# A change to a kernel

A Trainium2 kernel in raw Bass. Each change is traced through the code before it is run; then its result is given, and at the end why.

## The inputs

From the reference program:

~~~python
kernel_name = 'mk_vit_tower_d2_tok_img1024_r4_e839d7'
~~~

The reference program's inputs, by name, type and shape:

~~~text
x: float32 [16, 3, 96, 96]
L0_tok_ln1_w: float32 [768]
L0_tok_ln1_b: float32 [768]
L0_tok_lin_w: float32 [768, 256]
L0_tok_lin_b: float32 [256]
L0_tok_ln2_w: float32 [256]
L0_tok_ln2_b: float32 [256]
L0_tok_pos_embedding: float32 [1, 37, 256]
L0_tok_cls_token: float32 [1, 1, 256]
L0_attn_Wq: float32 [256, 256]
L0_attn_bq: float32 [256]
L0_attn_Wkv: float32 [32, 256]
L0_attn_bkv: float32 [32]
L0_attn_Wo: float32 [256, 256]
L0_attn_bo: float32 [256]
L0_ffn_gate_w: float32 [256, 8]
L0_ffn_gate_bias: float32 [8]
L0_ffn_w_gate: float32 [8, 256, 128]
L0_ffn_w_up: float32 [8, 256, 128]
L0_ffn_w_down: float32 [8, 128, 256]
L0_ffn_sw_gate: float32 [256, 256]
L0_ffn_sw_up: float32 [256, 256]
L0_ffn_sw_down: float32 [256, 256]
L1_attn_Wq: float32 [256, 256]
L1_attn_bq: float32 [256]
L1_attn_Wk: float32 [256, 256]
L1_attn_Wv: float32 [256, 256]
L1_attn_bv: float32 [256]
L1_attn_Wo: float32 [256, 256]
L1_attn_bo: float32 [256]
L1_attn_lna_w: float32 [256]
L1_attn_lnc_w: float32 [16]
L1_attn_lnd_w: float32 [16]
L1_attn_Wlq: float32 [16, 16]
L1_attn_blq: float32 [16]
L1_attn_Wlk: float32 [16, 16]
L1_attn_blk: float32 [16]
L1_attn_Wlv: float32 [16, 16]
L1_attn_blv: float32 [16]
L1_attn_temp: float32 []
L1_attn_threshold: float32 []
L1_attn_factor: float32 []
L1_ffn_w_gate: float32 [768, 256]
L1_ffn_w_up: float32 [768, 256]
L1_ffn_w_down: float32 [256, 768]
~~~

## The kernel

This version passes the check below. Parts that the changes do not touch are left out, as marked.

~~~python
from contextlib import ExitStack
import concourse.bass as bass
from concourse import mybir
F32 = mybir.dt.float32
ALU = mybir.AluOpType
ACT = mybir.ActivationFunctionType
AX = mybir.AxisListType
P = 128
B = 16
NG = 6
T = NG * NG + 1
PS = 16
NC = 3
D = 256
KD = D // P
HD = 16
NH = 8
NT = B * T
TT = 5
LAST = NT - (TT - 1) * P
NP = TT * P
CB = B // 2
CH = CB * T
KW = NH * T
G3 = 3 * T
# ... lines 26 to 51 left out
KSCALE = HD ** -0.25
# ... lines 53 to 55 left out
N_ATTN_W = 6 + 1 + 6 + 1
def fills():
    f = []
    for t in range(TT):
        f.append((("ad", t), "act"))
# ... lines 61 to 92 stand in the diff
    f.append((("lgT",), "act"))
    for e in range(NX + 1):
        if e < NX:
            for c in range(2):
                f.append((("g", e, c), "act"))
                f.append((("u", e, c), "dve"))
        if 1 <= e <= NE or e == NX:
            for i in range(3):
                f.append((("d", min(e - 1, NE), i), "dve"))
    f.extend((("fw", n), "dve" if n % 2 else "act") for n in range(9))
    for i in range(3):
        f.append((("xT", 2, i), "dve" if i == 1 else "act"))
    us = range(2)
    f.extend((("nc", "q", 1, u), "dve") for u in us)
    f.extend((("nc", "k", 1, u), "act") for u in us)
    f.extend((("vt", u), "dve") for u in us)
    f.extend((("nv", 1, u), "act") for u in us)
    f.extend((("nc", "k", 2, u), "act") for u in us)
    f.extend((("vr", 0, j), "dve") for j in range(2))
    f.extend((("nv", 2, u), "act") for u in us)
    for a in (1, 2, 3):
        f.append((("fS", a, 0), "dve"))
        f.append((("fV", a), "act"))
        f.append((("fS", a, 1), "dve"))
        if a == 1:
            f.extend((("vr", 0, j), "dve") for j in range(2, 4))
            f.extend((("vr", 1, j), "dve") for j in range(4))
        else:
            f.extend((("out", a - 1, u), "act") for u in us)
        f.extend((("fPT", a, u), "act") for u in us)
        if a == 1:
            f.append((("nc", "k", 3, 0), "act"))
        if a == 3:
            f.append((("df",), "dve"))
        f.extend((("O", a, u), "dve") for u in us)
        if a == 1:
            f.append((("nc", "k", 3, 1), "act"))
        f.extend((("OT", a, u), "dve") for u in us)
        if a < 3:
            f.extend((("nc", "q", a + 1, u), "dve") for u in us)
        if a == 1:
            f.extend((("nv", 3, u), "act") for u in us)
    f.extend((("out", 3, u), "dve") for u in us)
    for i in range(3):
        f.append((("wo", 1, i), "dve"))
    for i in range(3):
        f.append((("xT", 3, i), "dve" if i == 1 else "act"))
    f.extend((("ga", o, c), "act") for o in range(FC) for c in range(2))
    for c in range(len(UC)):
        f.append((("up", c), "act"))
        if c == 0:
            f.append((("mx", 1), "dve"))
    f.extend((("mx", n), "dve") for n in (2, 3, 4))
# ... lines 146 to 155 left out
OWN, TWICE, THRICE = (2, 6, 9)
INTO_Q = (7, 10)
KEY_POWER = (1, 5, 8)
def build(nc, i, out):
    with ExitStack() as ctx:
        def sb(name, *shape):
            return ctx.enter_context(nc.sbuf_tensor(name, list(shape), F32))
        def sem(name):
            return ctx.enter_context(nc.semaphore(name))
# ... lines 165 to 199 left out
        raw = {n: cut(small, KD * D).rearrange("p (o i) -> p o i", o=KD) for n in ("q0", "o0")}
# ... lines 201 to 208 left out
        xT = sb("xT", P, KD, NP)
        att = sb("att", P, KD * NP)
        attT = att[:, :].rearrange("p (k t) -> p k t", k=KD)
        wT = {n: sb("wT_" + n, P, KD, D) for n in raw}
        composed = {"q": wT["q1"], 1: wT["k1"], 2: k_two, 3: k_three}
        wkvT = sb("wkvT", P, KD, 2, HD)
# ... lines 215 to 219 left out
        bq8 = sb("bq8", 2 * NH, NH, HD)
        bqh = sb("bqh", P, 2 * NH)
        bv_row = sb("bv_row", P, HD)
        vb = sb("vb", G3, 6, HD)
# ... lines 224 to 261 left out
        ident = sb("ident", P, P)
        ones = sb("ones", P, P)
        head_of = sb("head_of", P, NH)
        slot_of = sb("slot_of", G3, 3)
        mean_m = sb("mean_m", P, NH, HD)
        rep_i = sb("rep_i", HD, NH, HD)
        rep_c = sb("rep_c", HD, NH, HD)
# ... lines 269 to 274 left out
        wl = sb("wl", HD, 3, HD)
        wl8 = sb("wl8", HD, 3, NH, HD)
        blr = sb("blr", HD, 3)
        wlT = sb("wlT", P, 11, P)
        bl = sb("bl", P, 4)
        cst = sb("cst", P, 16)
# ... lines 281 to 285 left out
        c_bq1, c_bv1, c_lna = cols[:, 14:16], cols[:, 16:18], cols[:, 18:20]
        c_bk0 = cols[:, 20:21]
        c_lnc, c_lnd, c_temp, c_thr, c_fac = (cols[:, n:n + 1] for n in range(22, 27))
        c_hbq1 = cols[:, 28:30]
        q_w = sb("q_w", P, 3)
        k_w = sb("k_w", P, 3, NH)
# ... lines 292 to 300 left out
        first = sb("first", T, 2)
# ... lines 302 to 320 left out
        (patch_w_in, cols_in, attn_w_in, rows_in, pos_in, moe_in, ffn_in, out_stored) = (
            sem(n) for n in ("patch_w_in", "cols_in", "attn_w_in", "rows_in", "pos_in", "moe_in", "ffn_in",
# ... lines 323 to 329 left out
        values_in = sem("values_in")
# ... lines 331 to 353 left out
        wl8_ready = sem("wl8_ready")
# ... lines 355 to 362 left out
        silu_scaled = sem("silu_scaled")
        silu_on_grid = sem("silu_on_grid")
# ... lines 365 to 370 stand in the diff
            who, nth = NTH[key]
            eng.wait_ge(emptied_by[who], nth)
        def bank_of(key):
            return banks[FILL[key] % 8]
        def take(eng, key):
            filled(eng, key)
            return bank_of(key)
# ... lines 378 to 383 left out
        def _(sp):
# ... lines 385 to 395 left out
            for col, name in ((c_bq1, "L1_attn_bq"), (c_bv1, "L1_attn_bv"), (c_lna, "L1_attn_lna_w")):
# ... lines 397 to 399 left out
            sp.dma_start(bv_row[:, :], kv[HD:2 * HD].partition_broadcast(P)).then_inc(cols_in, 16)
            for col, v in ((c_bk0, kv[0:HD]), (c_lnc, i["L1_attn_lnc_w"]), (c_lnd, i["L1_attn_lnd_w"])):
                sp.dma_start(col, v.unsqueeze(0).to_broadcast([NH, HD]).unsqueeze(2)).then_inc(cols_in, 16)
# ... lines 403 to 408 left out
            for k in range(KD):
                rows = slice(k * P, (k + 1) * P)
                sp.dma_start(w_eg[:, k, :, :], i["L0_ffn_w_gate"][:, rows, :].rearrange("e p i -> p e i")).then_inc(moe_in, 16)
                sp.dma_start(w_eu[:, k, :, :], i["L0_ffn_w_up"][:, rows, :].rearrange("e p i -> p e i")).then_inc(moe_in, 16)
# ... lines 413 to 415 left out
            filled(sp, ("cst",))
            for n, name in enumerate(("w_gate", "w_up")):
                sp.dma_start(fraw[n].rearrange("p (o i) -> p o i", o=FC),
                             i["L1_ffn_" + name].rearrange("(o p) i -> p o i", p=P)).then_inc(ffn_in, 16)
            sp.dma_start(fraw[2].rearrange("p (o i) -> p o i", o=KD),
                         i["L1_ffn_w_down"].rearrange("(o p) i -> p o i", p=P)).then_inc(ffn_in, 16)
# ... lines 422 to 428 left out
        def _(pool):
            links = [0]
            def link(ins):
                links[0] += 1
                ins.then_inc(pool_chain, 1)
                pool.wait_ge(pool_chain, links[0])
# ... lines 435 to 477 left out
            pool.wait_ge(values_in, 1)
# ... lines 479 to 492 left out
            pool.wait_ge(scales_in_use, 1)
# ... lines 494 to 500 left out
            def spread(a, u, heads_):
                keys = keys_n[:, u, 0:CF].rearrange("p (m k) -> p m k", m=B)
                for n in heads_:
                    ins = pool.tensor_scalar(fkeys[a - 1][:, u, :, n, :], keys, k_w[:, a - 1, n:n + 1], 1.0, ALU.mult, ALU.mult)
# ... lines 505 to 519 left out
        def _(act):
            links = [0]
            def link(ins):
                links[0] += 1
                ins.then_inc(act_chain, 1)
                act.wait_ge(act_chain, links[0])
            def empty(ins):
                ins.then_inc(emptied_by["act"], 1)
# ... lines 528 to 530 left out
            for name, arg in (("q0", "L0_attn_Wq"), ("o0", "L0_attn_Wo"), ("q1", "L1_attn_Wq"),
                              ("k1", "L1_attn_Wk"), ("v1", "L1_attn_Wv"), ("o1", "L1_attn_Wo")):
                act.dma_start(raw[name], i[arg].rearrange("(o p) i -> p o i", p=P)).then_inc(attn_w_in, 16)
            act.dma_start(raw_kv[0:2 * HD, :], i["L0_attn_Wkv"]).then_inc(attn_w_in, 16)
            for n, name in enumerate(("lq", "lk", "lv")):
                act.dma_start(wl[:, n, :], i["L1_attn_W" + name]).then_inc(attn_w_in, 16)
                act.dma_start(blr[:, n:n + 1], i["L1_attn_b" + name].unsqueeze(1), allow_slow_non_contiguous=True).then_inc(attn_w_in, 16)
            act.dma_start(gate_w[:, :, :], i["L0_ffn_gate_w"].rearrange("(k p) e -> p k e", p=P)).then_inc(attn_w_in, 16)
            roots = [0]
            def inverse_root(rows, cols, scale=1.0, bias=eps_c):
                roots[0] += 1
                act.wait_ge(var_ready, roots[0])
                link(act.activation(var[0:rows, cols], mv[0:rows, cols, 1], ACT.Ln, scale=scale, bias=bias[0:rows, 0:1]))
                act.activation(rstd[0:rows, cols], var[0:rows, cols], ACT.Exp, scale=-0.5).then_inc(rstd_ready, 1)
            def root_of_tiles(j):
                inverse_root(P if j < 2 else LAST, slice(2 * j, min(2 * j + 2, TT)))
# ... lines 547 to 549 left out
            for t in range(TT):
                n = P if t < TT - 1 else LAST
                b = take(act, ("ad", t))
                empty(act.copy(addend[0:n, t, :], b[0:n, 0:D + 1]))
            act.wait_ge(cols_in, 16 * N_COLS)
            for g in range(2):
                for k in range(1, 6, 2):
# ... lines 557 to 572 stand in the diff
                    tiles = 2 if j < 2 else 1
                    for k in range(KD):
                        dst = xT[:, k, 2 * j * P:(2 * j + tiles) * P].rearrange("p (t c) -> p t c", c=P)
                        src = b[:, 0:tiles * D].rearrange("p (t k c) -> p t k c", k=KD, c=P)[:, :, k, :]
                        if scales is None:
                            ins = act.copy(dst, src)
                        else:
# ... lines 580 to 585 stand in the diff
                if g == 1:
                    emptied(act, ("bq",))
                    act.wait_ge(attn_cleared, 1)
                for x in range(min(3, 2 * NH - 3 * g)):
                    n = 3 * g + x
                    ins = act.activation(qT_bth[:, n], b[:, x * 4 * T:(x + 1) * 4 * T].rearrange("p (b t) -> p b t", b=4),
                                         ACT.Identity, bias=bqh[:, n:n + 1])
                empty(ins)
            def exps(u, j):
                emptied(act, ("S", u, j))
                v = probs[:, u, :, 2 * j:2 * j + 2, :]
                act.activation(v, v, ACT.Exp).then_inc(exp_done, 1)
            def probs_turned(u, t):
                b = take(act, ("PT", u, t))
                n = min(P, R - t * P)
                empty(act.copy(probsT[u][:, :, t * P:t * P + n], b[0:G3, 0:3 * P].rearrange("p (g r) -> p g r", g=3)[:, :, 0:n]))
            def heads_out(u, g):
                b = take(act, ("PV", u, g))
# ... lines 604 to 615 stand in the diff
                act.copy(cst[:, 6:10], b[:, 6:10])
                act.activation(cst[:, 11:13], b[:, 11:13], ACT.Identity, bias=bl[:, 1:2])
                act.copy(cst[:, 10:11], bl[:, 1:2])
# ... lines 619 to 635 stand in the diff
                heads_out(0, g)
            for t in range(0, RT, 2):
# ... lines 638 to 640 left out
            def weight_turned(n):
                w, j = n // 3, n % 3
                b = take(act, ("fw", n))
                if w < 2:
# ... lines 645 to 651 stand in the diff
                empty(act.copy(logits[:, c * NP // 2:(c + 1) * NP // 2], b[0:NE, 0:NP // 2]))
            b = take(act, ("lgT",))
# ... lines 654 to 667 left out
            act.wait_ge(scales_in_use, 1)
# ... lines 669 to 677 left out
            def keys_root(a, u):
                b = take(act, ("nv", a, u))
# ... lines 680 to 683 left out
                emptied(act, ("nv", a, u))
# ... lines 685 to 797 left out
        def _(dve):
            links = [0]
            def link(ins):
                links[0] += 1
                ins.then_inc(dve_chain, 1)
                dve.wait_ge(dve_chain, links[0])
# ... lines 804 to 809 left out
            def empty(ins):
                ins.then_inc(emptied_by["dve"], 1)
# ... lines 812 to 814 left out
            def variance_given(ins, between=None):
                roots[0] += 1
                ins.then_inc(var_ready, 1)
                if between:
                    between()
                dve.wait_ge(rstd_ready, roots[0])
            def make_table():
# ... lines 822 to 827 left out
                dve.tensor_copy(table[:, D:D + 1], first[:, 1:2])
                link(dve.scalar_tensor_tensor(out=table[:, 0:D], in0=r_ln2b[0:T, :], scalar=first[:, 1:2],
                                              in1=table[:, 0:D], op0=ALU.mult, op1=ALU.add))
                dve.tensor_copy(first[:, 0:1], ident[0:T, 0:1]).then_inc(table_ready, 1)
# ... lines 832 to 835 left out
            def layer_norm(n, stats, between=None, each=None):
# ... lines 837 to 841 left out
                variance_given(ins, between)
# ... lines 843 to 861 left out
            variance_given(ins, make_table)
# ... lines 863 to 870 left out
            dve.tensor_scalar(mean_m[:, :, :], head_of[:, :].unsqueeze(2).to_broadcast([P, NH, HD]), 1.0 / HD, None, ALU.mult)
            id16 = ident[0:HD, 0:HD].unsqueeze(1).to_broadcast([HD, NH, HD])
            dve.tensor_scalar(rep_i[:, :, :], id16, 0.0, None, ALU.add)
            dve.tensor_scalar(rep_c[:, :, :], id16, -1.0 / HD, None, ALU.add)
            dve.wait_ge(cols_in, 16 * N_COLS)
            for n in range(3):
                ins = dve.tensor_scalar(temps[:, 0, n:n + 1], c_temp, 0.005 * n, None, ALU.add)
            link(ins)
# ... lines 879 to 884 stand in the diff
                    empty(dve.tensor_scalar(patch_columns(k, g), patches_turned(b),
                                            c_ln1w[:, k:k + 1], c_ln1b[:, k:k + 1], ALU.mult, ALU.add))
            dve.wait_ge(rows_in, 16 * 5)
# ... lines 888 to 893 stand in the diff
                cs = slice(ts.start, ts.stop)
                v = h[0:n, cs, :]
                empty(dve.tensor_tensor(v, b[0:n, 0:len(ts) * D].rearrange("p (t n) -> p t n", t=len(ts)),
                                        r_lin[0:n, :].unsqueeze(1).to_broadcast([n, len(ts), D]), ALU.add))
                emptied(dve, ("y", j))
                for t in ts:
                    ins = dve.bn_stats(st[0:n, t, :], h[0:n, t, :])
# ... lines 901 to 907 stand in the diff
                    ins = dve.tensor_scalar(h[0:n, t, :], h[0:n, t, :], mv[0:n, t, 0:1], masked[0:n, t:t + 1],
                                            ALU.subtract, ALU.mult)
                link(ins)
                link(dve.tensor_tensor(v, v, r_ln2w[0:n, :].unsqueeze(1).to_broadcast([n, len(ts), D]), ALU.mult))
# ... lines 912 to 926 stand in the diff
            link(dve.tensor_tensor(temps[:, 0, :], temps[:, 0, :], temps[:, 1, :], ALU.mult))
# ... lines 928 to 935 stand in the diff
            def add_projection(n):
                dve.wait_ge(xn_ready, TT * (1 if n == 0 else 3))
                dve.tensor_tensor(h[:, 0:TT - 1, :], h[:, 0:TT - 1, :],
                                  r_bo[n][:, :].unsqueeze(1).to_broadcast([P, TT - 1, D]), ALU.add)
# ... lines 940 to 951 left out
            def scores(u, j):
                b = take(dve, ("S", u, j))[:, 0:RT * 2 * T].rearrange("p (t s k) -> p t s k", t=RT, s=2)
                link(dve.tensor_reduce(row_max[:, u, j], b, AX.X, ALU.max))
                empty(dve.tensor_tensor(probs[:, u, :, 2 * j:2 * j + 2, :], b,
                                        row_max[:, u, j].unsqueeze(3).to_broadcast([P, RT, 2, T]), ALU.subtract))
            def row_sums(u, j):
                dve.wait_ge(exp_done, 4 * u + j + 1)
                link(dve.tensor_reduce(row_sum[:, u, j], probs[:, u, :, 2 * j:2 * j + 2, :], AX.X, ALU.add))
                dve.reciprocal(row_sum[:, u, j], row_sum[:, u, j]).then_inc(sums_ready, 1)
            def probs_turned(u, t):
                b = take(dve, ("PT", u, t))
                n = min(P, R - t * P)
                empty(dve.tensor_copy(probsT[u][:, :, t * P:t * P + n],
                                      b[0:G3, 0:3 * P].rearrange("p (g r) -> p g r", g=3)[:, :, 0:n]))
# ... lines 966 to 968 left out
            emptied(dve, ("bq",))
            for g in range(0, 6, 2):
                b = take(dve, ("q0", g))
# ... lines 972 to 997 stand in the diff
            def dequantise(w, step):
                v = fraw[w].rearrange("p (n k) -> p n k", k=BLK)
# ... lines 1000 to 1005 stand in the diff
                    link(dve.reciprocal(bi[:, w, :], bs[:, w, :]))
                elif step == 2:
# ... lines 1008 to 1021 left out
            def top2(values, rank, n):
                other = values.unsqueeze(2).to_broadcast([P, TT, n, n])
                own = values.unsqueeze(3).to_broadcast([P, TT, n, n])
# ... lines 1025 to 1027 left out
                link(dve.tensor_tensor(gb, gb, low[:, 0:n, 0:n].unsqueeze(1).to_broadcast([P, TT, n, n]), ALU.mult))
# ... lines 1029 to 1031 left out
            link(dve.tensor_tensor(sfc, sc[:, :, :], r_gb[:, :].unsqueeze(1).to_broadcast([P, TT, NE]), ALU.add))
# ... lines 1033 to 1035 left out
            link(dve.tensor_tensor(tmp.rearrange("p t (g j) -> p t g j", j=2), pair,
                                   grk.unsqueeze(3).to_broadcast([P, TT, 4, 2]), ALU.mult))
# ... lines 1038 to 1042 left out
            link(dve.tensor_tensor(route[:, :, :], route[:, :, :], den.unsqueeze(2).to_broadcast([P, TT, NE]), ALU.mult))
# ... lines 1044 to 1051 left out
            def add_expert(e):
                for j in range(3):
# ... lines 1054 to 1064 left out
                            ins = dve.tensor_tensor(v, src, v, ALU.add)
                    empty(ins)
                    if e == NE:
# ... lines 1068 to 1074 stand in the diff
                if 1 <= e <= NE or e == NX:
                    stats = add_expert(min(e - 1, NE))
                for w, step in DEQUANTISE[e]:
# ... lines 1078 to 1089 left out
            b = take(dve, ("xT", 2, 1))
            for k in range(KD):
                ins = dve.tensor_scalar(xT[:, k, 2 * P:4 * P].rearrange("p (t c) -> p t c", c=P),
# ... lines 1093 to 1099 left out
            def queries(a, u):
                b = take(dve, ("nc", "q", a, u))
                if a == 1:
                    dst = queries_n[:, u, TF:].rearrange("p (f b t) -> p f b t", f=KD, t=2 * TF)[:, :, :, 0:TF]
                    empty(dve.tensor_tensor(dst, b[:, 0:CF].rearrange("p (f b t) -> p f b t", f=KD, t=TF),
                                            c_q1.unsqueeze(2).unsqueeze(3).to_broadcast([P, KD, CB, TF]), ALU.add))
# ... lines 1106 to 1110 left out
            def keys_over_heads(a, u):
                lo = POOL_HEADS[a - 1]
                dve.tensor_tensor(fkeys[a - 1][:, u, :, lo:NH, :],
                                  keys_n[:, u, 0:CF].rearrange("p (m k) -> p m k", m=B).unsqueeze(2).to_broadcast([P, B, NH - lo, TF]),
                                  k_w[:, a - 1, lo:NH].unsqueeze(1).unsqueeze(3).to_broadcast([P, B, NH - lo, TF]),
                                  ALU.mult).then_inc(fkeys_spread_dve, 1)
            def values_spread(u, j):
                b = take(dve, ("vr", u, j))
                empty(dve.tensor_tensor(fvalsT[:, u, 4 * j:4 * j + 4, :].rearrange("p m (h d) -> p m h d", h=NH),
                                        b[:, :].rearrange("p (m h d) -> p m h d", m=4, h=NH),
                                        head_of[:, :].unsqueeze(1).unsqueeze(3).to_broadcast([P, 4, NH, HD]), ALU.mult))
# ... lines 1122 to 1355 left out
        def _(pe):
            at_fill = [0]
            def fill(key):
                n = FILL[key]
                assert n == at_fill[0], key
                at_fill[0] += 1
                if n >= 8:
                    emptied(pe, FILLS[n - 8][0])
                return banks[n % 8]
            def full(ins):
                ins.then_inc(bank_filled, 1)
            def keep_awake(b, n):
                for _ in range(n):
                    pe.matmul(b[:, 0:P], ones[:, :], ident[:, :], start=True, stop=True)
            def product(out_, pairs):
                for n, (a_, b_) in enumerate(pairs):
                    ins = pe.matmul(out_, a_, b_, start=(n == 0), stop=(n == len(pairs) - 1))
                return ins
            pe.wait_ge(consts_ready, N_CONSTS)
            sel = rsd_all[0:T, 0:NT]
            for t in range(TT):
                rows = P if t < TT - 1 else LAST
# ... lines 1378 to 1381 left out
                full(product(b[0:rows, 0:D + 1], [(sel[:, t * P:t * P + rows], table)]))
            pp = patches[0:96, :].rearrange("p (w k n) -> p w k n", w=NG, k=6)
            for g in range(2):
                for k in range(6):
# ... lines 1386 to 1390 left out
                        if g:
                            pe.wait_ge(patches_ready_pool, 1)
# ... lines 1393 to 1398 stand in the diff
                for k in range(6):
                    emptied(pe, ("xp", k, 1))
                for t in range(2 * j, min(2 * j + 2, TT)):
# ... lines 1402 to 1435 stand in the diff
                    if j == 0:
                        keep_awake(b, awake)
                    for t in range(2 * j, min(2 * j + 2, TT)):
                        pe.wait_ge(xn_ready, (ready - 1) * TT + t + 1)
                        for k in range(KD):
                            at_ = (t % 2) * D + k * P
                            ins = pe.transpose(b[:, at_:at_ + P], xn[:, t, k * P:(k + 1) * P], ident[:, :])
                    if (n, j) == (3, 2):
                        pe.wait_ge(mx_ready, 1)
                        ins = pe.transpose(b[:, D:D + P], mx[:, 0:1].to_broadcast([P, P]), ident[:, :])
                    full(ins)
            def columns(key, w, cols_):
# ... lines 1448 to 1454 stand in the diff
            def by_quadrant(b, at_, w, m=2 * HD):
                for k in range(KD):
                    for j in range(4):
                        ins = pe.matmul(b[32 * j:32 * j + m, at_:at_ + 4 * T].rearrange("p (u c) -> p u c", u=2),
# ... lines 1459 to 1462 left out
            full(by_quadrant(b, 0, lambda k: wkvT[:, k, :, :].rearrange("p n d -> p (n d)")))
            for g in range(6):
                b = fill(("q0", g))
                for x in range(min(3, 2 * NH - 3 * g)):
                    n = 3 * g + x
# ... lines 1468 to 1481 stand in the diff
                    for s in range(2):
                        for j in range(4):
                            rows = slice(32 * j, 32 * j + HD)
                            row = (2 * u + s) * R + t * P
                            ins = pe.matmul(bs_[j][:, (2 * t + s) * T:(2 * t + s + 1) * T],
                                            qT[rows, row:row + P],
                                            kT[rows, u, s * T:(s + 1) * T], start=True, stop=True)
                            if (t, s) == (RT - 1, 1):
                                full(ins)
            def probs_turned(u):
# ... lines 1492 to 1494 left out
                for t in range(RT):
                    b = fill(("PT", u, t))
                    for g in range(3):
                        ins = pe.transpose(b[0:G3, g * P:(g + 1) * P],
                                           probs[:, u, t, 3 * g:3 * g + 3, :].rearrange("p s k -> p (s k)"), ident[:, :])
                    full(ins)
            def attention_values(u):
# ... lines 1502 to 1505 left out
                for x in range(2):
                    b = fill(("PV", u, x))
                    for m in range(4):
                        g, s = divmod(4 * x + m, 3)
                        for h_ in range(2):
                            for q in range(4):
                                at_ = (2 * q + h_) * T
                                ins = pe.matmul(b[32 * q:32 * q + 32, m * 2 * T:(m + 1) * 2 * T].rearrange("p (i t) -> p i t", i=2),
                                                vals[0:G3, 3 * u + g, s, h_, :], by_half[:, g, :, at_:at_ + T],
                                                start=(h_ == 0), stop=(h_ == 1))
                    full(ins)
            def project(n, w, js=range(3)):
                for j in js:
                    b = fill(("wo", n, j))
                    for t in range(2 * j, min(2 * j + 2, TT)):
                        rows = P if t < TT - 1 else LAST
                        ins = product(b[0:rows, (t % 2) * D:(t % 2 + 1) * D],
                                      [(attT[:, k, t * P:t * P + rows], w[:, k, :]) for k in range(KD)])
                    full(ins)
            emptied(pe, ("k0",))
            for g in range(6):
# ... lines 1527 to 1561 stand in the diff
            for x in range(2):
                emptied(pe, ("PV", 0, x))
            project(0, wT["o0"], (0,))
# ... lines 1565 to 1567 left out
            project(0, wT["o0"], (1, 2))
            def weight_turned(n):
# ... lines 1570 to 1572 left out
                for x in range(2):
                    for o in range(2):
                        if w < 2:
                            src = fraw[w][:, (2 * j + o) * D + x * P:(2 * j + o) * D + (x + 1) * P]
                        else:
# ... lines 1578 to 1584 stand in the diff
                full(product(b[0:NE, 0:NP // 2], [(gate_w[:, k, :], xT[:, k, c * NP // 2:(c + 1) * NP // 2]) for k in range(KD)]))
            b = fill(("lgT",))
            for c in range(2):
                emptied(pe, ("lg", c))
            for t in range(TT):
                ins = pe.transpose(b[:, t * NE:(t + 1) * NE], logits[:, t * P:(t + 1) * P], ident[0:NE, 0:NE])
            full(ins)
            pe.wait_ge(moe_in, 16 * 8)
            def down(e):
                parts = [(e % 3, w_ed[:, e, :])] if e < NE else [(e % 3, w_sd[:, 0, :]), ((e + 1) % 3, w_sd[:, 1, :])]
                emptied(pe, ("u", e if e < NE else e + 1, 1))
                for j in range(3):
                    b = fill(("d", e, j))
                    for t in range(2 * j, min(2 * j + 2, TT)):
                        rows = P if t < TT - 1 else LAST
                        ins = product(b[0:rows, (t % 2) * D:(t % 2 + 1) * D],
                                      [(hid[:, s_, t * P:t * P + rows], w) for s_, w in parts])
# ... lines 1602 to 1617 left out
            turn(2, 3)
            for j in range(3):
                emptied(pe, ("xT", 2, j))
            us = range(2)
            xf = xT[:, :, 0:NT].rearrange("p k (b t) -> p k b t", t=T)
            def projection(key, w):
                u = key[-1]
                b = fill(key)
                for f in range(KD):
                    ins = product(b[:, f * P:(f + 1) * P].rearrange("p (b t) -> p b t", t=TF),
                                  [(w[:, k, f * P:(f + 1) * P], xf[:, k, u * CB:(u + 1) * CB, 0:TF]) for k in range(KD)])
                full(ins)
            def variance(a, u):
                emptied(pe, ("nc", "k", a, u))
                b = fill(("nv", a, u))
                full(product(b[:, 0:CF], [(mean_m.rearrange("p h d -> p (h d)"), sqr[:, KEYS[a, u] % NR, :])]))
            def values_by_key(u, js):
                for j in js:
# ... lines 1636 to 1638 left out
                    rows = slice(32 * j, 32 * j + 32)
# ... lines 1640 to 1654 left out
            def query_variance(a):
                b = fill(("fV", a))
                for u in us:
                    pe.wait_ge(q_squared, 2 * (a - 1) + u + 1)
                    for n in range(2):
                        at_ = 32 * 4 * n
# ... lines 1661 to 1751 left out
            for c, (lo, hi) in enumerate(UC):
                b = fill(("up", c))
                at_ = lo
# ... lines 1755 to 1765 left out
            for t in range(TT):
                rows = P if t < TT - 1 else LAST
# ... lines 1768 to 1796 left out
~~~

## The check

Each version is built for the chip and then run in the instruction-level simulator with its race detector on. The run must end, and the outputs must be finite and agree with the reference within bounds. A version can fail by a data race, a semaphore race, a deadlock, NaN or inf, wrong values, a read of memory that it has not written, or a refusal by the build. The simulator fills memory that was never written with NaN and refuses most reads of bytes that still belong to an earlier tile. The race detector takes semaphore waits and drains, with what follows from them, as order. Queue order serves between TensorE's matmuls and transposes, except in the row-tile case below; on another engine it does not order a compute instruction's write after an earlier compute instruction's read, whatever the distance. It also counts as data races, when nothing orders them, two engines on one PSUM bank and 32-partition quadrant, reads included; two matmuls from different row tiles of one tiling mode into one bank and quadrant; and two Pool instructions in which different Q7 cores both read or both write the same 16 partitions, the cores being counted from each operand's start partition. A wait on an engine's compute instruction covers its earlier compute instructions. Most reads of SBUF or PSUM bytes last written under another tensor's name are refused, padding included.

## Change 1, to the kernel above

~~~diff
--- before.py
+++ after.py
@@ -61,32 +61,34 @@
     for g in range(2):
         for k in range(6):
             f.append((("xp", k, g), "act" if k % 2 else "dve"))
-    for i in range(3):
+    for i in range(2):
         f.append((("y", i), "dve"))
-    for n in ("q0", "o0", "v1", "o1"):
-        f.append((("wT", n), "act"))
-    f.append((("wkvT",), "act"))
     f.append((("wl",), "dve"))
     f.append((("wn",), "dve"))
     f.append((("bl",), "dve"))
     f.append((("bq",), "act"))
+    f.append((("y", 2), "dve"))
+    f.extend((("wT", n), "act") for n in ("q0", "o0"))
+    f.append((("wkvT",), "act"))
+    f.extend((("pw", n), "act") for n in range(2))
+    f.extend((("wc", n), "act") for n in ("q", 1))
     for i in range(3):
         f.append((("xT", 0, i), "act"))
     f.append((("k0",), "dve"))
     for g in range(6):
         f.append((("q0", g), "act" if g % 2 else "dve"))
-    f.append((("v0",), "dve"))
     for u in range(2):
         f.extend((("S", u, j), "dve") for j in range(4))
-    f.extend((("pw", n), "act") for n in range(2))
-    f.extend((("wc", n), "act") for n in ("q", 1, 2, 3))
-    f.append((("cst",), "act"))
+    f.append((("v0",), "dve"))
     for u in range(2):
         f.extend((("PT", u, t), "act" if u == 0 or t % 2 == 0 else "dve") for t in range(RT))
         if u:
             f.append((("wo", 0, 0), "dve"))
         f.extend((("PV", u, g), "act") for g in range(2))
     f.extend((("wo", 0, j), "dve") for j in range(1, 3))
+    f.extend((("wT", n), "act") for n in ("v1", "o1"))
+    f.extend((("wc", n), "act") for n in (2, 3))
+    f.append((("cst",), "act"))
     for i in range(3):
         f.append((("xT", 1, i), "act"))
     f.extend((("lg", c), "act") for c in range(2))
@@ -365,6 +367,7 @@
         o_ready = sem("o_ready")
         df_ready = sem("df_ready")
         scales_in_use = sem("scales_in_use")
+        q_bias_ready = sem("q_bias_ready")
         def filled(eng, key):
             eng.wait_ge(bank_filled, FILL[key] + 1)
         def emptied(eng, key):
@@ -557,16 +560,26 @@
                     b = take(act, ("xp", k, g))
                     empty(act.activation(patch_columns(k, g), patches_turned(b),
                                          ACT.Identity, scale=c_ln1w[:, k:k + 1], bias=c_ln1b[:, k:k + 1]))
+            def attn_weight(n):
+                b = take(act, ("wT", n))
+                empty(act.copy(wT[n].rearrange("p k o -> p (k o)"), b[:, :]))
+            def powers(n):
+                b = take(act, ("pw", n))
+                empty(act.copy(wlT[:, 5 + 3 * n:8 + 3 * n, :].rearrange("p m n -> p (m n)"), b[:, 0:3 * P]))
+            def composed_weights(n):
+                b = take(act, ("wc", n))
+                empty(act.mul(composed[n].rearrange("p k o -> p (k o)"), b[:, :], KSCALE))
             for j in range(2):
                 root_of_tiles(j)
-            for n in ("q0", "o0", "v1", "o1"):
-                b = take(act, ("wT", n))
-                empty(act.copy(wT[n].rearrange("p k o -> p (k o)"), b[:, :]))
+            b = take(act, ("bq",))
+            empty(act.copy(bqh[:, :], b[:, 0:2 * NH]))
+            attn_weight("q0")
+            attn_weight("o0")
             b = take(act, ("wkvT",))
             empty(act.copy(wkvT.rearrange("p k n d -> p (k n d)"), b[:, 0:4 * HD]))
             root_of_tiles(2)
-            b = take(act, ("bq",))
-            empty(act.copy(bqh[:, :], b[:, 0:2 * NH]))
+            for n in range(2):
+                powers(n)
             def turned(n, scales=None, js=range(3)):
                 for j in js:
                     b = take(act, ("xT", n, j))
@@ -580,6 +593,8 @@
                             ins = act.mul(dst, src, scales[:, k:k + 1])
                     empty(ins)
             inverse_root(P, slice(0, TT))
+            for n in ("q", 1):
+                composed_weights(n)
             turned(0)
             for g in range(1, 6, 2):
                 b = take(act, ("q0", g))
@@ -604,12 +619,6 @@
                 m = CB * u + 4 * g
                 empty(act.copy(attT[:, :, m * T:(m + 4) * T].rearrange("p i (b t) -> p b i t", t=T),
                                b[:, 0:8 * T].rearrange("p (b i t) -> p b i t", b=4, i=2)))
-            def powers(n):
-                b = take(act, ("pw", n))
-                empty(act.copy(wlT[:, 5 + 3 * n:8 + 3 * n, :].rearrange("p m n -> p (m n)"), b[:, 0:3 * P]))
-            def composed_weights(n):
-                b = take(act, ("wc", n))
-                empty(act.mul(composed[n].rearrange("p k o -> p (k o)"), b[:, :], KSCALE))
             def constants():
                 b = take(act, ("cst",))
                 act.activation(cst[:, 0:6], b[:, 0:6], ACT.Identity, bias=bl[:, 2:3])
@@ -619,17 +628,8 @@
                 empty(act.activation(cst[:, 13:15], b[:, 13:15], ACT.Identity, bias=bl[:, 0:1]))
             for j in range(4):
                 exps(0, j)
-            powers(0)
-            exps(1, 0)
-            powers(1)
-            exps(1, 1)
-            composed_weights("q")
-            exps(1, 2)
-            composed_weights(1)
-            exps(1, 3)
-            for n in (2, 3):
-                composed_weights(n)
-            constants()
+            for j in range(4):
+                exps(1, j)
             for t in range(RT):
                 probs_turned(0, t)
             for g in range(2):
@@ -645,7 +645,12 @@
                     empty(act.copy(fT[w][:, :, j * D:(j + 1) * D], b[:, :].rearrange("p (k o) -> p k o", k=KD)))
                 else:
                     empty(act.copy(fT[2][:, 2 * j:2 * j + 2, :], b[:, :].rearrange("p (c o) -> p c o", c=2)))
+            attn_weight("v1")
+            attn_weight("o1")
+            composed_weights(2)
             inverse_root(P, slice(0, TT))
+            composed_weights(3)
+            constants()
             turned(1)
             for c in range(2):
                 b = take(act, ("lg", c))
@@ -879,6 +884,7 @@
             dve.tensor_scalar(temps[:, 1, :], temps[:, 0, :], 0.0, None, ALU.is_gt)
             link(dve.tensor_scalar(temps[:, 2, :], temps[:, 0, :], 1.0, None, ALU.not_equal))
             dve.tensor_scalar(temps[:, 3, :], temps[:, 0, :], 1e-37, None, ALU.max).then_inc(temps_ready, 1)
+            dve.tensor_scalar(c_hbq1, c_bq1, KSCALE, None, ALU.mult).then_inc(q_bias_ready, 1)
             for g in range(2):
                 for k in range(0, 6, 2):
                     b = take(dve, ("xp", k, g))
@@ -888,6 +894,16 @@
             dve.wait_ge(attn_w_in, 16 * N_ATTN_W)
             dve.tensor_copy(bq8[:, :, :], bq16[:, :].unsqueeze(1).to_broadcast([2 * NH, NH, HD]))
             dve.tensor_copy(wl8[:, :, :, :], wl[:, :, :].unsqueeze(2).to_broadcast([HD, 3, NH, HD])).then_inc(wl8_ready, 1)
+            def small_matrices():
+                b = take(dve, ("wl",))
+                empty(dve.tensor_tensor(wlT[:, 0:4, :].rearrange("p m (h d) -> p m h d", h=NH),
+                                        b[:, :].rearrange("p (m h d) -> p m h d", m=4, h=NH),
+                                        head_of[:, :].unsqueeze(1).unsqueeze(3).to_broadcast([P, 4, NH, HD]), ALU.mult))
+                b = take(dve, ("wn",))
+                empty(dve.tensor_tensor(wlT[:, 4, :].rearrange("p (h d) -> p h d", h=NH), b[:, 0:P].rearrange("p (h d) -> p h d", h=NH),
+                                        head_of[:, :].unsqueeze(2).to_broadcast([P, NH, HD]), ALU.mult))
+                b = take(dve, ("bl",))
+                empty(dve.tensor_copy(bl[:, :], b[:, 0:4]))
             for j in range(3):
                 b = take(dve, ("y", j))
                 n, ts = (P if j < 2 else LAST), tiles_of(j)
@@ -901,7 +917,7 @@
                 link(ins)
                 for t in ts:
                     ins = dve.bn_aggr(mv[0:n, t, :], st[0:n, t, :])
-                variance_given(ins)
+                variance_given(ins, small_matrices if j == 1 else None)
                 emptied(dve, ("ad", ts[-1]))
                 link(dve.tensor_tensor(masked[0:n, cs], rstd[0:n, cs], addend[0:n, cs, D], ALU.mult))
                 for t in ts:
@@ -912,15 +928,6 @@
                 link(dve.tensor_tensor(v, v, addend[0:n, cs, 0:D], ALU.add))
                 stats = statistics(ts)
             layer_norm(2, stats)
-            b = take(dve, ("wl",))
-            empty(dve.tensor_tensor(wlT[:, 0:4, :].rearrange("p m (h d) -> p m h d", h=NH),
-                                    b[:, :].rearrange("p (m h d) -> p m h d", m=4, h=NH),
-                                    head_of[:, :].unsqueeze(1).unsqueeze(3).to_broadcast([P, 4, NH, HD]), ALU.mult))
-            b = take(dve, ("wn",))
-            empty(dve.tensor_tensor(wlT[:, 4, :].rearrange("p (h d) -> p h d", h=NH), b[:, 0:P].rearrange("p (h d) -> p h d", h=NH),
-                                    head_of[:, :].unsqueeze(2).to_broadcast([P, NH, HD]), ALU.mult))
-            b = take(dve, ("bl",))
-            empty(dve.tensor_copy(bl[:, :], b[:, 0:4]))
             dve.wait_ge(temps_rooted, 1)
             link(dve.tensor_scalar(temps[:, 0, :], temps[:, 0, :], -1.0, None, ALU.add))
             link(dve.tensor_tensor(temps[:, 1, :], temps[:, 1, :], temps[:, 2, :], ALU.mult))
@@ -928,8 +935,8 @@
             link(dve.tensor_scalar(q_w[:, :], temps[:, 0, :], 1.0, c_lnc, ALU.add, ALU.mult))
             link(dve.tensor_scalar(q_w[:, :], q_w[:, :], c_lnd, SM, ALU.mult, ALU.mult))
             for a in range(3):
-                dve.tensor_scalar(k_w[:, a, :], head_of[:, :], q_w[:, a:a + 1], None, ALU.mult)
-            dve.tensor_scalar(c_hbq1, c_bq1, KSCALE, None, ALU.mult).then_inc(scales_in_use, 1)
+                ins = dve.tensor_scalar(k_w[:, a, :], head_of[:, :], q_w[:, a:a + 1], None, ALU.mult)
+            ins.then_inc(scales_in_use, 1)
             link(dve.tensor_reduce(image_rows16[:, :, :], ident.rearrange("p (j s k) -> p s k j", j=4, s=2), AX.X, ALU.add))
             dve.tensor_copy(image_rows[:, :, :, :],
                             image_rows16[:, :, :].unsqueeze(2).to_broadcast([P, 2, NH, TF])).then_inc(image_rows_ready, 1)
@@ -972,26 +979,24 @@
                 ns = slice(3 * g, 3 * g + 3)
                 empty(dve.tensor_tensor(qT_bth[:, ns], b[:, 0:12 * T].rearrange("p (n b t) -> p n b t", n=3, b=4),
                                         bqh[:, ns].unsqueeze(2).unsqueeze(3).to_broadcast([P, 3, 4, T]), ALU.add))
-            b = take(dve, ("v0",))[:, 0:6 * HD].rearrange("p (u g d) -> p u g d", u=2, g=3)
-            bv = bv_row[:, :].unsqueeze(1).unsqueeze(1)
-            v = vb.rearrange("p (u g) d -> p u g d", u=2)
-            link(dve.memset(vb[64:G3, :, :], 0.0))
-            link(dve.tensor_tensor(v[:, :, 0:2, :], b[0:G3, :, 0:2, :], bv[0:G3].to_broadcast([G3, 2, 2, HD]), ALU.add))
-            ins = dve.tensor_tensor(v[0:2 * T, :, 2, :], b[0:2 * T, :, 2, :],
-                                    bv_row[0:2 * T, :].unsqueeze(1).to_broadcast([2 * T, 2, HD]), ALU.add)
-            empty(ins)
-            dve.tensor_copy(first[:, 0:1], ident[0:T, 0:1]).then_inc(values_in, 1)
-            scores(0, 0)
-            scores(0, 1)
-            scores(0, 2)
-            row_sums(0, 0)
-            scores(0, 3)
-            for j in range(3):
-                row_sums(0, j + 1)
+            def values():
+                b = take(dve, ("v0",))[:, 0:6 * HD].rearrange("p (u g d) -> p u g d", u=2, g=3)
+                bv = bv_row[:, :].unsqueeze(1).unsqueeze(1)
+                v = vb.rearrange("p (u g) d -> p u g d", u=2)
+                link(dve.memset(vb[64:G3, :, :], 0.0))
+                link(dve.tensor_tensor(v[:, :, 0:2, :], b[0:G3, :, 0:2, :], bv[0:G3].to_broadcast([G3, 2, 2, HD]), ALU.add))
+                ins = dve.tensor_tensor(v[0:2 * T, :, 2, :], b[0:2 * T, :, 2, :],
+                                        bv_row[0:2 * T, :].unsqueeze(1).to_broadcast([2 * T, 2, HD]), ALU.add)
+                empty(ins)
+                dve.tensor_copy(first[:, 0:1], ident[0:T, 0:1]).then_inc(values_in, 1)
+            for j in range(4):
+                scores(0, j)
+            for j in range(4):
+                row_sums(0, j)
+            for j in range(4):
                 scores(1, j)
-            row_sums(1, 0)
-            scores(1, 3)
-            for j in range(1, 4):
+            values()
+            for j in range(4):
                 row_sums(1, j)
             for t in range(1, RT, 2):
                 probs_turned(1, t)
@@ -1000,6 +1005,7 @@
                 s_ = bs[:, w, :].unsqueeze(2).to_broadcast([P, FC * NB, BLK])
                 i_ = bi[:, w, :].unsqueeze(2).to_broadcast([P, FC * NB, BLK])
                 if step == 0:
+                    dve.wait_ge(ffn_in, 48)
                     link(dve.tensor_reduce(bs[:, w, :], v, AX.X, ALU.max, apply_absolute_value=True))
                 elif step == 1:
                     link(dve.tensor_scalar(bs[:, w, :], bs[:, w, :], 1.0 / QWT, TINY, ALU.mult, ALU.max))
@@ -1068,7 +1074,6 @@
                         emptied(dve, ("d", e, j))
                         ins = statistics(tiles_of(j))
                 return ins
-            dve.wait_ge(ffn_in, 48)
             for e in range(NX + 1):
                 if e < NX:
                     hidden(e)
@@ -1393,6 +1398,24 @@
                     for w in range(3):
                         ins = pe.transpose(b[:, 96 * w:96 * w + 96], pp[:, 3 * g + w, k, :], ident[0:96, 0:96])
                     full(ins)
+            def small_matrices():
+                ci = rep_i.rearrange("p h d -> p (h d)")
+                cc_ = rep_c.rearrange("p h d -> p (h d)")
+                mats = ((0, cc_), (1, cc_), (2, ci))
+                pe.wait_ge(wl8_ready, 1)
+                w8 = [wl8[:, n, :, :].rearrange("p h d -> p (h d)") for n in range(3)]
+                b = fill(("wl",))
+                for m, (n, c_) in enumerate(mats):
+                    product(b[:, m * P:(m + 1) * P], [(w8[n], c_)])
+                full(product(b[:, 3 * P:4 * P], [(ci, w8[1])]))
+                b = fill(("wn",))
+                full(product(b[:, 0:P], [(ci, w8[2])]))
+                b = fill(("bl",))
+                for m, (n, c_) in enumerate((*mats, (1, ci))):
+                    ins = product(b[:, m:m + 1], [(c_, blr[:, n:n + 1])])
+                full(ins)
+                b = fill(("bq",))
+                full(product(b[:, 0:2 * NH], [(bq8.rearrange("p n d -> p (n d)"), ident[0:2 * NH, 0:2 * NH])]))
             pe.wait_ge(patch_w_in, 16 * NC)
             for j in range(3):
                 b = fill(("y", j))
@@ -1402,34 +1425,39 @@
                     rows = P if t < TT - 1 else LAST
                     ins = product(b[0:rows, (t % 2) * D:(t % 2 + 1) * D], [(patT[:, k, t * P:t * P + rows], lin_w[:, k, :]) for k in range(6)])
                 full(ins)
-            pe.wait_ge(attn_w_in, 16 * N_ATTN_W)
-            for n in ("q0", "o0", "v1", "o1"):
+                if j == 1:
+                    pe.wait_ge(attn_w_in, 16 * N_ATTN_W)
+                    small_matrices()
+            def attn_weight(n):
                 b = fill(("wT", n))
                 for k in range(KD):
                     for o in range(KD):
                         ins = pe.transpose(b[:, k * D + o * P:k * D + (o + 1) * P], raw[n][:, o, k * P:(k + 1) * P], ident[:, :])
                 full(ins)
+            attn_weight("q0")
+            attn_weight("o0")
             b = fill(("wkvT",))
             for k in range(KD):
                 ins = pe.transpose(b[:, 2 * HD * k:2 * HD * (k + 1)], raw_kv[0:2 * HD, k * P:(k + 1) * P], ident[0:2 * HD, 0:2 * HD])
             full(ins)
-            ci = rep_i.rearrange("p h d -> p (h d)")
-            cc_ = rep_c.rearrange("p h d -> p (h d)")
-            mats = ((0, cc_), (1, cc_), (2, ci))
-            pe.wait_ge(wl8_ready, 1)
-            w8 = [wl8[:, n, :, :].rearrange("p h d -> p (h d)") for n in range(3)]
-            b = fill(("wl",))
-            for m, (n, c_) in enumerate(mats):
-                product(b[:, m * P:(m + 1) * P], [(w8[n], c_)])
-            full(product(b[:, 3 * P:4 * P], [(ci, w8[1])]))
-            b = fill(("wn",))
-            full(product(b[:, 0:P], [(ci, w8[2])]))
-            b = fill(("bl",))
-            for m, (n, c_) in enumerate((*mats, (1, ci))):
-                ins = product(b[:, m:m + 1], [(c_, blr[:, n:n + 1])])
-            full(ins)
-            b = fill(("bq",))
-            full(product(b[:, 0:2 * NH], [(bq8.rearrange("p n d -> p (n d)"), ident[0:2 * NH, 0:2 * NH])]))
+            q_, k_, v_, nk, nv = range(5)
+            emptied(pe, ("bl",))
+            for n in range(2):
+                if n:
+                    emptied(pe, ("pw", 0))
+                b = fill(("pw", n))
+                for m, (left, right) in enumerate(((nk, KEY_POWER[n]), (nv, (OWN, TWICE)[n]), (nv, (q_, INTO_Q[0])[n]))):
+                    ins = product(b[:, m * P:(m + 1) * P], [(wlT[:, left, :], wlT[:, right, :])])
+                full(ins)
+            def composed_weights(n, name, m):
+                b = fill(("wc", n))
+                for k in range(KD):
+                    for o in range(KD):
+                        ins = product(b[:, k * D + o * P:k * D + (o + 1) * P],
+                                      [(raw[name][:, o, k * P:(k + 1) * P], wlT[:, m, :])])
+                full(ins)
+            composed_weights("q", "q1", q_)
+            composed_weights(1, "k1", KEY_POWER[0])
             def turn(n, ready, awake=0):
                 for j in range(3):
                     b = fill(("xT", n, j))
@@ -1448,7 +1476,7 @@
                 b = fill(key)
                 n = cols_.stop - cols_.start
                 full(product(b[:, 0:n], [(w(k), xT[:, k, cols_]) for k in range(KD)]))
-            turn(0, 1, awake=6)
+            turn(0, 1, awake=2)
             emptied(pe, ("wkvT",))
             emptied(pe, ("xT", 0, 2))
             xq = xT[:, :, 0:NT].rearrange("p k (u c) -> p k u c", u=2)
@@ -1468,14 +1496,15 @@
                     m = min(2 * HD, D - n * HD)
                     ins = by_quadrant(b, x * 4 * T, lambda k: wT["q0"][:, k, n * HD:n * HD + m], m)
                 full(ins)
-            b = fill(("v0",))
-            for u in range(2):
-                for g in range(3):
-                    rows = (3 if g < 2 else 2) * T
-                    at_ = CH * u + G3 * g
-                    ins = product(b[0:rows, (3 * u + g) * HD:(3 * u + g + 1) * HD],
-                                  [(xT[:, k, at_:at_ + rows], wkvT[:, k, 1, :]) for k in range(KD)])
-            full(ins)
+            def values_of_tokens():
+                b = fill(("v0",))
+                for u in range(2):
+                    for g in range(3):
+                        rows = (3 if g < 2 else 2) * T
+                        at_ = CH * u + G3 * g
+                        ins = product(b[0:rows, (3 * u + g) * HD:(3 * u + g + 1) * HD],
+                                      [(xT[:, k, at_:at_ + rows], wkvT[:, k, 1, :]) for k in range(KD)])
+                full(ins)
             def attention_scores(u):
                 bs_ = [fill(("S", u, j)) for j in range(4)]
                 for t in range(RT):
@@ -1527,35 +1556,7 @@
                 emptied(pe, ("q0", g))
             for u in range(2):
                 attention_scores(u)
-            q_, k_, v_, nk, nv = range(5)
-            emptied(pe, ("wn",))
-            for n in range(2):
-                if n:
-                    emptied(pe, ("pw", 0))
-                b = fill(("pw", n))
-                for m, (left, right) in enumerate(((nk, KEY_POWER[n]), (nv, (OWN, TWICE)[n]), (nv, (q_, INTO_Q[0])[n]))):
-                    ins = product(b[:, m * P:(m + 1) * P], [(wlT[:, left, :], wlT[:, right, :])])
-                full(ins)
-            for n, name, m in (("q", "q1", q_), (1, "k1", KEY_POWER[0]), (2, "k1", KEY_POWER[1]), (3, "k1", KEY_POWER[2])):
-                if n == 3:
-                    emptied(pe, ("pw", 1))
-                b = fill(("wc", n))
-                for k in range(KD):
-                    for o in range(KD):
-                        ins = product(b[:, k * D + o * P:k * D + (o + 1) * P],
-                                      [(raw[name][:, o, k * P:(k + 1) * P], wlT[:, m, :])])
-                full(ins)
-            pe.wait_ge(scales_in_use, 1)
-            blk, blv = bl[:, 3:4], bl[:, 2:3].to_broadcast([P, KD])
-            b = fill(("cst",))
-            product(b[:, 0:2], [(wlT[:, OWN, :], c_bv1)])
-            product(b[:, 2:4], [(wlT[:, TWICE, :], c_bv1), (wlT[:, OWN, :], blv)])
-            product(b[:, 4:6], [(wlT[:, THRICE, :], c_bv1), (wlT[:, TWICE, :], blv), (wlT[:, OWN, :], blv)])
-            product(b[:, 6:8], [(wlT[:, INTO_Q[0], :], c_bv1), (wlT[:, q_, :], blv)])
-            product(b[:, 8:10], [(wlT[:, INTO_Q[1], :], c_bv1), (wlT[:, INTO_Q[0], :], blv), (wlT[:, q_, :], blv)])
-            product(b[:, 11:12], [(wlT[:, KEY_POWER[0], :], blk)])
-            product(b[:, 12:13], [(wlT[:, KEY_POWER[0], :], blk), (wlT[:, KEY_POWER[1], :], blk)])
-            full(product(b[:, 13:15], [(wlT[:, q_, :], c_hbq1)]))
+            values_of_tokens()
             probs_turned(0)
             attention_values(0)
             probs_turned(1)
@@ -1578,7 +1579,23 @@
                             src = fraw[w][:, o * FI + (2 * j + x) * P:o * FI + (2 * j + x + 1) * P]
                         ins = pe.transpose(b[:, x * D + o * P:x * D + (o + 1) * P], src, ident[:, :])
                 full(ins)
-            turn(1, 2, awake=6)
+            attn_weight("v1")
+            attn_weight("o1")
+            composed_weights(2, "k1", KEY_POWER[1])
+            emptied(pe, ("pw", 1))
+            composed_weights(3, "k1", KEY_POWER[2])
+            pe.wait_ge(q_bias_ready, 1)
+            blk, blv = bl[:, 3:4], bl[:, 2:3].to_broadcast([P, KD])
+            b = fill(("cst",))
+            product(b[:, 0:2], [(wlT[:, OWN, :], c_bv1)])
+            product(b[:, 2:4], [(wlT[:, TWICE, :], c_bv1), (wlT[:, OWN, :], blv)])
+            product(b[:, 4:6], [(wlT[:, THRICE, :], c_bv1), (wlT[:, TWICE, :], blv), (wlT[:, OWN, :], blv)])
+            product(b[:, 6:8], [(wlT[:, INTO_Q[0], :], c_bv1), (wlT[:, q_, :], blv)])
+            product(b[:, 8:10], [(wlT[:, INTO_Q[1], :], c_bv1), (wlT[:, INTO_Q[0], :], blv), (wlT[:, q_, :], blv)])
+            product(b[:, 11:12], [(wlT[:, KEY_POWER[0], :], blk)])
+            product(b[:, 12:13], [(wlT[:, KEY_POWER[0], :], blk), (wlT[:, KEY_POWER[1], :], blk)])
+            full(product(b[:, 13:15], [(wlT[:, q_, :], c_hbq1)]))
+            turn(1, 2)
             for c in range(2):
                 emptied(pe, ("xT", 1, 1 + c))
                 b = fill(("lg", c))
~~~

### Trace

1. Hunks in the diff's order.
   - `fills()`: ("wl",), ("wn",), ("bl",), ("bq",) move between y1 and y2; pw0, pw1, wc q, wc 1 move before xT0; v0 moves after the S fills; wT v1/o1, wc 2/3 and cst move after ("wo",0,2).
   - Semaphores: `q_bias_ready` is new.
   - ACT: helpers hoisted; bq, weights, powers, compositions, exps and constants reordered.
   - DVE: `c_hbq1` moved up with the new increment; `small_matrices` passed as `between` at j == 1; `scales_in_use` moves to the last `k_w` write; `values()` goes after `scores(1, j)`; the `ffn_in` wait moves into `dequantise` step 0.
   - PE: the same reordering, and `awake` goes 6 to 2 and 6 to 0.

2. Does PE issue fills in list order (`assert n == at_fill[0]`)? The ad fills are 0-4 and xp 5-16. Then y0 17, y1 18, wl 19, wn 20, bl 21, bq 22, y2 23, wT q0 24, wT o0 25, wkvT 26, pw0 27, pw1 28, wc q 29, wc 1 30, xT0 31-33, k0 34, q0 35-40, S 41-48, v0 49, then PT. PE runs `small_matrices()` after j == 1, then y2, q0, o0, wkvT, pw, wc, `turn(0, 1, awake=2)`, k0, q0, both `attention_scores`, `values_of_tokens()`. After `project(0, ..., (1, 2))` come v1, o1, wc 2, wc 3, cst, xT1. The orders agree.

3. Do the emptying engines keep their own order, since `emptied` counts by `nth`? ACT: bq, q0, o0, wkvT, pw0, pw1, wc q, wc 1, xT0, odd q0, PT; later v1, o1, wc 2, wc 3, cst, xT1. It matches the list. DVE: y0, y1, wl, wn, bl, y2, k0, even q0, S(0,0..3), S(1,0..3), v0, then odd PT of u = 1. It matches.

4. Can the bank ring lock? wl 19 waits for fill 11, y2 23 for 15, o0 25 for y0, wkvT 26 for y1, pw0 27 for wl, pw1 28 for wn and for `emptied(pe, ("pw", 0))`. ACT reaches pw0 after `root_of_tiles(2)`, which needs DVE's y2, fill 23, already issued by PE. wc 1 (30) waits for bq 22, emptied before the root. xT0 (31) waits for y2. No cycle.

5. Does DVE's `between` deadlock? `ins.then_inc(var_ready, 1)` comes first, so ACT serves root 1 before it takes bq. DVE takes wl, whose fill needs `wl8_ready` and `attn_w_in`; DVE raised `wl8_ready` before the y loop. Then `rstd_ready` is awaited with the same `roots[0]`. The helper's `b` is local, so the caller's `n`, `ts` and `v` survive.

6. Who writes wlT before pw reads it? DVE writes 0:4, then 4, then `bl`; PE waits `emptied(pe, ("bl",))`, DVE's newest of the three, so all are covered. pw0 reads 3, 4, 1, 2, 0; ACT writes 5-7. pw1 reads 5, 6, 7 after pw0 was emptied; ACT writes 8-10. wc q reads slot 0, wc 1 slot 1, wc 2 slot 5, wc 3 slot 8 after `emptied(pe, ("pw", 1))`. Closed.

7. Attention. S(1) fills 45-48 wait for q0 fills 37-40. v0, 49, waits for S(0,0), 41, which DVE empties without PE's help. DVE runs scores(0), then row_sums(0) waiting `exp_done` 1-4; ACT's exps(0) needs only S emptied. Then scores(1), values, and row_sums(1) waiting 5-8. ACT issues exps in exactly that count order. `values_in` is later: `values()` itself takes only v0, but it stands behind DVE's waits in scores and row_sums(0). Pool's placement of its own waits is left out; no printed DVE line of this stretch waits on Pool.

8. Does v0 still read the right xT? xT is next overwritten by `turned(1)`, which takes xT1 fills that PE issues long after v0. wkvT is a separate tensor, awaited by `emptied(pe, ("wkvT",))`. Closed.

9. `c_hbq1`: written from `c_bq1` after DVE's `cols_in` wait; the increment sits on the write itself and PE waits `q_bias_ready` 1 before cst. That wait also orders `c_bv1`. bl is covered by step 6. `scales_in_use` still has one increment, now on the a == 2 write, and a wait on it covers a == 0 and 1. Its PE wait is gone; the printed cst operands are wlT, bl, `c_bv1` and `c_hbq1`, all covered. ACT's `constants()` reads bl after PE's chain through pw. Closed.

10. Could late raw reads meet overwritten bytes? raw v1, o1 and k1 are now read after layer 0's attention. SP's fraw loads follow `filled(sp, ("cst",))`; cst comes after v1, o1, wc 2 and wc 3 in PE order, so those loads stay behind every reader. `att` is declared after `raw` is used in `wT = {... for n in raw}`, so a raw view inside att would have to be added after that. The placement of q1, k1, v1, o1 and k_two is left out, so another alias cannot be excluded or shown.

11. `ffn_in`: step 0 is the first read of each fraw part, and it waits for 48, all three loads. Steps 1 and 2 follow on the same engine. SP's loads need only cst filled, which PE reaches without DVE's expert loop. No cycle.

12. The late stretch, with PV(1,0) at a: wo1 a+2, wo2 a+3, v1 a+4, o1 a+5, wc 2 a+6, wc 3 a+7, cst a+8, xT1 a+9. cst waits for PV(1,0), emptied by ACT before v1. ACT's `inverse_root` after wc 2 needs DVE's layer norm, which needs wo fills already issued. Up to cst PE stalls on nothing that sits behind that root; xT1 does, through `xn_ready`, but the root needs nothing from xT1. Closed.

13. Tensor rules: `keep_awake(b, 2)` writes columns that transposes overwrite, and with 0 no matmul is issued. The 16-row products go to their own banks, each released through `emptied`. Per the Trainium skill's PSUM page, sharing is judged by bank and quadrant, and each fill waits for the reader eight fills back.

14. wT q0 and wT o0 are read by PE after waits on later ACT counts (`("xT", 0, 2)`, PV), which include them. wT v1/o1 and k_two/k_three precede xT1 in ACT's count, and later xT waits cover them.

15. Weighing: every printed order and count closes. The riskiest new access is the late read of raw v1, o1 and k1, closed for the fraw loads by `filled(sp, ("cst",))`; only an unseen alias leaves doubt. The forecast is a pass.

Verdict before the run: it passes the check (chance of passing: 79 in 100).

### Result

The version passed the check. It also gave the right result on a Trainium2 chip.

## Why change 1 passed

A near version deadlocked:

~~~text
DeadlockException: Deadlock detected!
simulate(): machine quiescent with 36 timeline(s) still parked — deadlock:
  core 0 I-147: parked on SemWait { wait: SyncWait { sync_type: semaphore, id: 123, ant_name: Some("values_in"), wait_mode: sem_ge_imm, wait_value: Some(1), wait_reg: None }, receive_overhead_ns: 35 }
  core 0 I-1819: parked on SemWait { wait: SyncWait { sync_type: semaphore, id: 102, ant_name: Some("dve_emptied"), wait_mode: sem_ge_imm, wait_value: Some(10), wait_reg: None }, receive_overhead_ns: 12 }
[cut]
~~~

From that version to this one:

~~~diff
--- before.py
+++ after.py
@@ -62,12 +62,12 @@
         for k in range(6):
             f.append((("xp", k, g), "act" if k % 2 else "dve"))
-    f.append((("y", 0), "dve"))
+    for i in range(2):
+        f.append((("y", i), "dve"))
     f.append((("wl",), "dve"))
     f.append((("wn",), "dve"))
     f.append((("bl",), "dve"))
     f.append((("bq",), "act"))
-    for i in range(1, 3):
-        f.append((("y", i), "dve"))
-    f.append((("wT", "q0"), "act"))
+    f.append((("y", 2), "dve"))
+    f.extend((("wT", n), "act") for n in ("q0", "o0"))
     f.append((("wkvT",), "act"))
     f.extend((("pw", n), "act") for n in range(2))
@@ -81,5 +81,4 @@
         f.extend((("S", u, j), "dve") for j in range(4))
     f.append((("v0",), "dve"))
-    f.append((("wT", "o0"), "act"))
     for u in range(2):
         f.extend((("PT", u, t), "act" if u == 0 or t % 2 == 0 else "dve") for t in range(RT))
@@ -571,9 +570,10 @@
                 b = take(act, ("wc", n))
                 empty(act.mul(composed[n].rearrange("p k o -> p (k o)"), b[:, :], KSCALE))
-            root_of_tiles(0)
+            for j in range(2):
+                root_of_tiles(j)
             b = take(act, ("bq",))
             empty(act.copy(bqh[:, :], b[:, 0:2 * NH]))
-            root_of_tiles(1)
             attn_weight("q0")
+            attn_weight("o0")
             b = take(act, ("wkvT",))
             empty(act.copy(wkvT.rearrange("p k n d -> p (k n d)"), b[:, 0:4 * HD]))
@@ -629,5 +629,4 @@
             for j in range(4):
                 exps(0, j)
-            attn_weight("o0")
             for j in range(4):
                 exps(1, j)
@@ -1427,5 +1426,5 @@
                     ins = product(b[0:rows, (t % 2) * D:(t % 2 + 1) * D], [(patT[:, k, t * P:t * P + rows], lin_w[:, k, :]) for k in range(6)])
                 full(ins)
-                if j == 0:
+                if j == 1:
                     pe.wait_ge(attn_w_in, 16 * N_ATTN_W)
                     small_matrices()
@@ -1437,4 +1436,5 @@
                 full(ins)
             attn_weight("q0")
+            attn_weight("o0")
             b = fill(("wkvT",))
             for k in range(KD):
@@ -1558,5 +1558,4 @@
                 attention_scores(u)
             values_of_tokens()
-            attn_weight("o0")
             probs_turned(0)
             attention_values(0)
~~~

The easiest break is the DVE count. The code's rule is that `emptied` waits for `NTH[key]` on one counter, so the list must name DVE's banks in the order in which DVE empties them.

DVE runs `variance_given(ins, small_matrices if j == 1 else None)`, so its order is y0, y1, wl, wn, bl, y2. After six even xp fills, `for i in range(2):` gives y0 7, y1 8, wl 9, wn 10, bl 11, y2 12. `emptied(dve, ("y", j))` at j == 1 therefore waits for 8, just reached, and `if j == 1:` on PE matches the list.

The near version listed y0, wl, wn, bl, bq, y1, with PE at `if j == 0:`, but left DVE's `small_matrices` at j == 1. The list then numbers bl 10 and y1 11. DVE empties y1 as its eighth and waits for 11 on its own counter, ahead of the `small_matrices` that would raise it. PE's `emptied(pe, ("bl",))` needs 10: likely I-1819, parked on `dve_emptied` 10. I-147, parked on `values_in`, is likely Pool's wait, downstream of the stalled DVE. The message does not print DVE's own wait.

The trace in hindsight. The forecast was right. Step 3 decided it: its DVE order y0, y1, wl, wn, bl, y2 matches the list. It did not work out DVE's own `emptied(dve, ("y", j))`, where the near version stuck; here that wait is for 8 at j == 1 and 12 at j == 2, both reached. Steps 4 and 5 close the ring and the `between` call, and their numbers recount correctly.

Step 10 is false on one point, which does not touch the verdict: it puts the declaration of `att` after the `wT` line, but `att = sb("att", P, KD * NP)` is printed before `wT = {n: sb("wT_" + n, P, KD, D) for n in raw}`. Since `wT["q1"]` and `wT["k1"]` are read right after, those keys were in `raw` by then. Step 7 left Pool's waits open, step 10 the placement of raw views, and step 11 assumed the order in the unprinted `DEQUANTISE`. The pass settles these for the checked run; the chip result was right as well.

To carry over. When bank fills are reordered under one per-engine emptied counter, number that engine's fills from the list and compare them with its program order, including callbacks such as `between` and the engine's waits on its own counter.
